# A change to a kernel

A Trainium2 kernel in raw Bass. Each change is traced through the code before it is run; then its result is given, and at the end why.

## The inputs

The reference program's inputs, by name, type and shape:

~~~text
x: float32 [32, 128, 128]
ctx_1024: float32 [32, 128, 128]
g_xattn: float32 [1]
g_ffn: float32 [1]
L0_xattn_W_q: float32 [16, 128, 8]
L0_xattn_W_k: float32 [16, 128, 8]
L0_xattn_W_v: float32 [16, 128, 8]
L0_xattn_W_o: float32 [128, 128]
L0_xattn_b_o: float32 [128]
L0_ffn_W1: float32 [512, 128]
L0_ffn_b1: float32 [512]
L0_ffn_W2: float32 [128, 512]
L0_ffn_b2: float32 [128]
~~~

## The kernel

This version passes the check below. Parts that the changes do not touch are left out, as marked.

~~~python
from contextlib import ExitStack
import concourse.bass as bass
from concourse import mybir
P = 128
D = 128
B = 32
H = 16
DK = D // H
FF = 4 * D
FC = FF // P
NPART = 3
PROD = NPART * NPART * DK
MROW = 96
QUAD = 4
UNITS = H // QUAD
PAIRS = H // 2
VW = 2 * DK + 1
BODY = 6
LEAD, LAG = 5, 4
RING = 6
FIRST = LAG + 1
LOOPS = (B - LEAD - 1 - FIRST) // BODY
LAST = FIRST + LOOPS * BODY
GROUP = 4
GROUPS = B // GROUP
XFIRST, XNEXT = 2, 8
LN_EPS = 1e-5
ALU = mybir.AluOpType
ACT = mybir.ActivationFunctionType
AX = mybir.AxisListType
F32 = mybir.dt.float32
BF16 = mybir.dt.bfloat16
assert BODY % RING == 0
def entry(T, m):
    return m if isinstance(T, int) else T * BODY + m
def live(T, m):
    return not isinstance(T, int) or 0 <= m < B
def steps(T, m, per=1, part=None):
    part = per if part is None else part
    if isinstance(T, int):
        return 0 if m < 0 else per * m + part if m < B else per * B
    assert per * m + part > 0
    return T * (BODY * per) + (per * m + part)
def after(eng, sem, T, m, per=1, part=None):
    value = steps(T, m, per, part)
    if not isinstance(value, int) or value > 0:
        eng.wait_ge(sem, value)
def transfers(T, m, ring, per=1):
    if isinstance(T, int):
        return 0 if m < 0 else 16 * per * (m // ring + 1)
    assert m // ring + 1 > 0
    return T * (16 * per * (BODY // ring)) + 16 * per * (m // ring + 1)
def landed(eng, sems, T, m, per=1):
    value = transfers(T, m, len(sems), per)
    if not isinstance(value, int) or value > 0:
        eng.wait_ge(sems[m % len(sems)], value)
def periods(eng, period):
    for n in range(-LEAD - 1, FIRST):
        period(0, n)
    with eng.Fori(0, LOOPS) as T:
        for n in range(FIRST, FIRST + BODY):
            period(T, n)
    for n in range(LAST, B + LAG):
        period(0, n)
def build(nc, x, ctxT, g_xattn, g_ffn, Wq, Wk, Wv, WoT, b_o, W1T, b1, W2T, b2, out, part_dram):
    with ExitStack() as es:
        def sb(name, shape, dt=F32):
            return es.enter_context(nc.sbuf_tensor(name, shape, dt))
        def ps(name, shape, dt=F32):
            return es.enter_context(nc.psum_tensor(name, shape, dt))
        def sem(name):
            return es.enter_context(nc.semaphore(name))
        xs = sb("xs", [P, B, D])
        ctx_sb = sb("ctx_sb", [D, RING, P])
        x2T = sb("x2T", [D, B * P])
        wq, wk, wv = sb("wq", [D, D]), sb("wk", [D, D]), sb("wv", [D, D])
        wo = sb("wo", [D, D])
        w1, w2 = sb("w1", [D, FF]), sb("w2", [P, FC * D])
        tern = sb("tern", [P, 2, FF])
        wsum = sb("wsum", [P, 2])
        wscale = sb("wscale", [P, 3, 2])
        b1_sb = sb("b1_sb", [P, FC])
        gate = sb("gate", [P, 2])
        tgate = sb("tgate", [P, 2])
        brow = sb("brow", [1, 2 * D])
        brest = sb("brest", [1, 2, 2 * D])
        bsplit = sb("bsplit", [1, NPART, 2 * D], BF16)
        bparts = sb("bparts", [NPART, 2 * D], BF16)
        ones3 = sb("ones3", [NPART, P], BF16)
        ones = sb("ones", [P, P])
# ... lines 91 to 93 left out
        st1 = sb("st1", [P, 2, 6])
        mv1 = sb("mv1", [P, 2, 2])
        nv1 = sb("nv1", [P, 2, 2])
# ... lines 97 to 99 left out
        parts = sb("parts", [P, 2, 2, NPART, P], BF16)
        rest = sb("rest", [P, 2, 2, P])
        qa = sb("qa", [P, RING, H, P], BF16)
        ka = sb("ka", [P, RING, H, P], BF16)
        va = sb("va", [P, RING, PAIRS, VW])
# ... lines 105 to 108 left out
        nT = sb("nT", [NPART * H, 2, P], BF16)
        probs = sb("probs", [P, 2, UNITS, QUAD * P])
        oT = sb("oT", [P, 2, 4 * P])
        rden = sb("rden", [P, 2, H])
        on = sb("on", [P, 2, D])
        onT = sb("onT", [D, 2, P])
        x2 = sb("x2", [P, 2, D])
        st2 = sb("st2", [P, 2, 6])
        mv2 = sb("mv2", [P, 2, 2])
        nv2 = sb("nv2", [P, 2, 2])
# ... lines 119 to 124 left out
        pO = ps("pO", [P, 4 * P])
        pR = ps("pR", [P, 4 * P])
        pA = ps("pA", [P, 4 * P])
        pB = ps("pB", [P, 4 * P])
        pAb = pA[:, :].bitcast(BF16)
        hbank = [pS[0], pS[1], pT[0], pT[1]]
        ybank = [pO, pR]
        x_in = [sem(f"x_in{i}") for i in range(3)]
        ctx_in = [sem(f"ctx_in{i}") for i in range(RING)]
        proj_in, w_in, small_in, bias_in = sem("proj_in"), sem("w_in"), sem("small_in"), sem("bias_in")
        parts_stored = [sem(f"parts_stored{i}") for i in range(3)]
        aug_loaded = [sem(f"aug_loaded{i}") for i in range(RING)]
        max_loaded = [sem(f"max_loaded{i}") for i in range(2)]
        out_stored = [sem(f"out_stored{i}") for i in range(2)]
        ident_zero, ident_made, identb_made, consts_made = (
            sem("ident_zero"), sem("ident_made"), sem("identb_made"), sem("consts_made"))
        pool_zero, dve_zero, krows_made = sem("pool_zero"), sem("dve_zero"), sem("krows_made")
        gates_made, bias_step, bias_split = sem("gates_made"), sem("bias_step"), sem("bias_split")
        wsum_made, wtotal_made, wstep, w_made = sem("wsum_made"), sem("wtotal_made"), sem("wstep"), sem("w_made")
        scored, keyed, pv_done = sem("scored"), sem("keyed"), sem("pv_done")
        o_turned, on_turned, wo_done = sem("o_turned"), sem("on_turned"), sem("wo_done")
        max_turned, xh_turned, projected, xh2_turned = sem("max_turned"), sem("xh_turned"), sem("projected"), sem("xh2_turned")
        reduced, bn1_done, mv1_done, stats1 = sem("reduced"), sem("bn1_done"), sem("mv1_done"), sem("stats1")
        xh_made, rest_made, rden_made, on_made = sem("xh_made"), sem("rest_made"), sem("rden_made"), sem("on_made")
        x2_made, bn2_done, mv2_done, stats2 = sem("x2_made"), sem("bn2_done"), sem("mv2_done"), sem("stats2")
        exped, max_copied, o_copied, on_copied = sem("exped"), sem("max_copied"), sem("o_copied"), sem("on_copied")
        xh_copied, v_copied, first_made, x2_kept, xh2_copied = (
            sem("xh_copied"), sem("v_copied"), sem("first_made"), sem("x2_kept"), sem("xh2_copied"))
        nsplit, max_split, rs1_made, mid_made, parts_made, rs2_made, xh2_made = (
            sem("nsplit"), sem("max_split"), sem("rs1_made"), sem("mid_made"), sem("parts_made"), sem("rs2_made"),
            sem("xh2_made"))
        hidden, gelued, y_done, res_made = sem("hidden"), sem("gelued"), sem("y_done"), sem("res_made")
        x_dram = x.rearrange("b s d -> s b d")
        out_dram = out.rearrange("(g b) s d -> g s b d", b=GROUP)
        block = es.enter_context(nc.Block())
        @block.sync
        def _(sp):
            def load_context(T, m):
                after(sp, projected, T, m - RING)
                sp.dma_start(ctx_sb[:, m % RING], ctxT[:, entry(T, m), :]).then_inc(ctx_in[m % RING], 16)
            edges = [0, XFIRST, XNEXT, B]
            for i in range(3):
                sp.dma_start(xs[:, edges[i]:edges[i + 1], :], x_dram[:, edges[i]:edges[i + 1], :]).then_inc(x_in[i], 16)
                if i == 0:
                    load_context(0, 0)
            sp.wait_ge(bias_split, 1)
            sp.dma_start(bparts[:, :], bsplit[:, :, :]).then_inc(bias_in, 16)
            sp.wait_ge(pool_zero, 1)
            sp.wait_ge(dve_zero, 1)
            def period(T, n):
                if live(T, n + LEAD + 1) and not (isinstance(T, int) and n == -LEAD - 1):
                    load_context(T, n + LEAD + 1)
                m = n + LEAD - 1
                if live(T, m):
                    slot, dslot = m % 2, m % 3
                    after(sp, parts_made, T, m)
                    sp.dma_start(part_dram[dslot].rearrange("w i r s -> r (w i) s"),
                                 parts[:, slot].rearrange("p w i s -> p (w i) s")).then_inc(parts_stored[dslot], 16)
                    landed(sp, parts_stored, T, m)
                    qsrc = part_dram[dslot, 0].rearrange("i (k h) s -> (i k) (h s)", k=DK)
                    ksrc = part_dram[dslot, 1].rearrange("j (k h) s -> k j (h s)", k=DK)
                    sp.dma_start(qa[0:PROD, m % RING], qsrc.unsqueeze(1).to_broadcast([NPART * DK, NPART, H * P])
                                 ).then_inc(aug_loaded[m % RING], 16)
                    for i in range(NPART):
                        rows = slice(i * NPART * DK, (i + 1) * NPART * DK)
                        sp.dma_start(ka[rows, m % RING], ksrc).then_inc(aug_loaded[m % RING], 16)
            periods(sp, period)
            def store(T, g):
                group = g if isinstance(T, int) else T * 2 + g
                sp.wait_ge(res_made, group + 1)
                sp.dma_start(out_dram[group], res[:, g % 2]).then_inc(out_stored[g % 2], 16)
            with sp.Fori(0, GROUPS // 2) as T:
                for g in range(2):
                    store(T, g)
            for g in range(2):
                sp.wait_ge(out_stored[g], 16 * (GROUPS // 2))
        @block.gpsimd
        def _(pool):
            pool.memset(ident[:, :], 0.0).then_inc(ident_zero, 1)
            pool.wait_ge(ident_zero, 1)
            pool.affine_select(out=ident[:, :], in_=ident[:, :], compare_op=ALU.not_equal, fill=1.0, base=0,
                               pattern=[[-1, P]], channel_multiplier=1).then_inc(ident_made, 1)
            pool.memset(zeros[:, :], 0.0).then_inc(consts_made, 1)
            pool.memset(npart[:, :, :, :], 0.0).then_inc(consts_made, 1)
            pool.memset(mhalf[:, :], -0.5).then_inc(consts_made, 1)
            pool.wait_ge(consts_made, 3)
            pool.memset(qa[64:P].rearrange("p r h s -> p (r h s)").bitcast(F32), 0.0).then_inc(pool_zero, 1)
            pool.wait_ge(pool_zero, 1)
            def period(T, n):
                m = n + 1
                if live(T, m):
                    s = m % 2
                    after(pool, reduced, T, m, UNITS)
                    after(pool, max_turned, T, m - 2)
                    pool.tensor_tensor(npart[:, s, 0], nmax[:, s], zeros[:, 0:H], ALU.add).then_inc(nsplit, 1)
                    after(pool, nsplit, T, m, 4, 1)
                    pool.tensor_tensor(nrest[:, s, 0], nmax[:, s], npart[:, s, 0], ALU.subtract).then_inc(nsplit, 1)
                    after(pool, nsplit, T, m, 4, 2)
                    pool.tensor_tensor(npart[:, s, 1], nrest[:, s, 0], zeros[:, 0:H], ALU.add).then_inc(nsplit, 1)
                    after(pool, nsplit, T, m, 4, 3)
                    pool.tensor_tensor(npart[:, s, 2], nrest[:, s, 0], npart[:, s, 1], ALU.subtract
                                       ).then_inc(nsplit, 1)
                m = n + LEAD - 1
                s = m % 2
                if live(T, m):
                    after(pool, rest_made, T, m)
                    landed(pool, parts_stored, T, m - 2)
                    pool.tensor_tensor(parts[:, s, :, 1], rest[:, s], zeros[:, :].rearrange("p (w s) -> p w s", w=2),
                                       ALU.add).then_inc(mid_made, 1)
                k = n - 3
                if live(T, k):
                    after(pool, stats2, T, k)
                    pool.tensor_tensor(rs2[:, k % 2:k % 2 + 1], nv2[:, k % 2, 1:2], mhalf[:, :], ALU.pow
                                       ).then_inc(rs2_made, 1)
                    after(pool, rs2_made, T, k)
                if live(T, m):
                    after(pool, mid_made, T, m)
                    pool.tensor_tensor(parts[:, s, :, 2], rest[:, s], parts[:, s, :, 1], ALU.subtract
                                       ).then_inc(parts_made, 1)
                if live(T, k):
                    pool.tensor_scalar(xh2[:, k % 2], x2[:, k % 2], nv2[:, k % 2, 0:1], rs2[:, k % 2:k % 2 + 1],
                                       ALU.add, ALU.mult).then_inc(xh2_made, 1)
                m = n + LEAD + 1
                if live(T, m):
                    s = m % 2
                    after(pool, stats1, T, m)
                    pool.tensor_tensor(rs1[:, s:s + 1], nv1[:, s, 1:2], mhalf[:, :], ALU.pow).then_inc(rs1_made, 1)
            periods(pool, period)
        @block.scalar
        def _(act):
            for dst, src in ((wq, Wq), (wk, Wk), (wv, Wv), (wo, WoT)):
                act.dma_start(dst[:, :], src).then_inc(proj_in, 16)
            act.dma_start(gate[:, 0:1], g_xattn.partition_broadcast(P)).then_inc(small_in, 16)
            act.dma_start(gate[:, 1:2], g_ffn.partition_broadcast(P)).then_inc(small_in, 16)
            act.dma_start(brow[:, 0:D], b_o).then_inc(small_in, 16)
            act.dma_start(brow[:, D:2 * D], b2).then_inc(small_in, 16)
            act.dma_start(b1_sb[:, :], b1).then_inc(small_in, 16)
            act.dma_start(w1[:, :], W1T).then_inc(w_in, 16)
            act.dma_start(w2[:, :].rearrange("p (c d) -> p c d", c=FC), W2T).then_inc(w_in, 16)
            act.wait_ge(small_in, 16 * 5)
            act.activation(tgate[:, :], gate[:, :], ACT.Tanh).then_inc(gates_made, 1)
            act.wait_ge(dve_zero, 1)
            act.wait_ge(pool_zero, 1)
            def exp(T, n, u):
                if not live(T, n):
                    return
                after(act, keyed, T, n, UNITS, u + 1)
                after(act, pv_done, T, n - 2, 2, u // 2 + 1)
                act.activation(probs[:, n % 2, u], pT[u % 2][:, :], ACT.Exp, scale=float(DK) ** -0.5
                               ).then_inc(exped, 1)
            def period(T, n):
                exp(T, n - 1, 2)
                m = n - 2
                if live(T, m):
                    after(act, pv_done, T, m, 2)
                    after(act, o_turned, T, m - 2)
                    act.copy(oT[:, m % 2], pO[:, :]).then_inc(o_copied, 1)
                exp(T, n - 1, 3)
                m = n + 1
                if live(T, m):
                    s = m % 2
                    after(act, max_turned, T, m)
                    landed(act, max_loaded, T, m - 2)
                    act.copy(nT[:, s], pAb[0:NPART * H, 0:P]).then_inc(max_copied, 1)
                    after(act, max_copied, T, m)
                    act.dma_start(qa[MROW:MROW + NPART, m % RING], nT[:, s]).then_inc(max_loaded[s], 16)
                exp(T, n, 0)
                m = n - 4
                if live(T, m):
                    after(act, xh2_turned, T, m)
                    e = entry(T, m)
                    act.copy(x2T[:, bass.ds(e * P, P)], pB[:, 0:P]).then_inc(xh2_copied, 1)
                m = n + LEAD
                if live(T, m):
                    after(act, xh_turned, T, m)
                    act.copy(xhT[:, m % 2], pA[:, 0:P]).then_inc(xh_copied, 1)
                m = n - 3
                if live(T, m):
                    after(act, x2_made, T, m)
                    act.copy(xs[:, entry(T, m), :], x2[:, m % 2]).then_inc(x2_kept, 1)
                exp(T, n, 1)
                m = n - 2
                if live(T, m):
                    after(act, on_turned, T, m)
                    act.copy(onT[:, m % 2], pB[:, 0:P]).then_inc(on_copied, 1)
                m = n + LEAD
                if live(T, m):
                    after(act, projected, T, m)
                    stored_before(act, T, m)
                    act.copy(parts[:, m % 2, :, 0], pA[:, 0:2 * P].rearrange("p (w s) -> p w s", w=2)
                             ).then_inc(first_made, 1)
                    after(act, pv_done, T, m - RING, 2)
                    vdst = va[:, m % RING].rearrange("p (b j) w -> p b j w", b=2)
                    vsrc = pA[:, 2 * P:3 * P].rearrange("p (b r j k) -> p b r j k", b=2, r=2, j=4)
                    for r in range(2):
                        act.copy(vdst[:, :, :, r * DK:(r + 1) * DK], vsrc[:, :, r]).then_inc(v_copied, 1)
            def stored_before(eng, T, m):
                landed(eng, parts_stored, T, m - 2)
            periods(act, period)
            def gelu(T, g):
                group = g if isinstance(T, int) else T * 2 + g
                for c in range(FC):
                    act.wait_ge(hidden, group * FC + (c + 1))
                    if not isinstance(T, int) or g >= 2:
                        act.wait_ge(y_done, group - 1)
                    act.activation(hT[:, g % 2, c], hbank[c][:, :], ACT.Gelu, bias=b1_sb[:, c:c + 1]
                                   ).then_inc(gelued, 1)
# ... lines 332 to 335 left out
                    gelu(T, g)
        @block.vector
        def _(dve):
            dve.memset(va[:, :, :, :], 1.0)
            dve.memset(pO[:, :], 0.0)
            dve.memset(ones3[:, :], 1.0)
            dve.memset(ones[:, :], 1.0)
            dve.memset(ka[64:P].rearrange("p r h s -> p (r h s)").bitcast(F32), 0.0).then_inc(krows_made, 1)
            dve.wait_ge(krows_made, 1)
            dve.memset(ka[MROW:MROW + NPART], 1.0).then_inc(dve_zero, 1)
            dve.wait_ge(ident_made, 1)
            dve.tensor_copy(identb[:, :], ident[:, :]).then_inc(identb_made, 1)
            def split_biases():
                dve.wait_ge(small_in, 16 * 5)
                dve.tensor_copy(bsplit[:, 0], brow[:, :]).then_inc(bias_step, 1)
                dve.wait_ge(bias_step, 1)
                dve.tensor_tensor(brest[:, 0], brow[:, :], bsplit[:, 0], ALU.subtract).then_inc(bias_step, 1)
                dve.wait_ge(bias_step, 2)
                dve.tensor_copy(bsplit[:, 1], brest[:, 0]).then_inc(bias_step, 1)
                dve.wait_ge(bias_step, 3)
                dve.tensor_tensor(bsplit[:, 2], brest[:, 0], bsplit[:, 1], ALU.subtract).then_inc(bias_split, 1)
            def weight_sums():
                dve.wait_ge(w_in, 32)
                for i, w in enumerate((w1, w2)):
                    ins = dve.tensor_reduce(wsum[:, i:i + 1], w[:, :], AX.X, ALU.add, apply_absolute_value=True)
                ins.then_inc(wsum_made, 1)
            def ternary():
                dve.wait_ge(wtotal_made, 1)
                dve.tensor_scalar(wscale[:, 0], pR[:, 0:2], 1.0 / (D * FF), 1e-8, ALU.mult, ALU.max).then_inc(wstep, 1)
                dve.wait_ge(wstep, 1)
                dve.tensor_scalar(wscale[:, 1], wscale[:, 0], 0.5, None, ALU.mult).then_inc(wstep, 1)
                dve.tensor_scalar(wscale[:, 2], wscale[:, 0], -0.5, None, ALU.mult).then_inc(wstep, 1)
                dve.wait_ge(wstep, 3)
                for i, w in enumerate((w1, w2)):
                    step = 3 + 3 * i
                    dve.tensor_scalar(tern[:, 0], w[:, :], wscale[:, 1, i:i + 1], None, ALU.is_gt).then_inc(wstep, 1)
                    dve.wait_ge(wstep, step + 1)
                    dve.scalar_tensor_tensor(out=tern[:, 1], in0=w[:, :], scalar=wscale[:, 2, i:i + 1],
                                             in1=tern[:, 0], op0=ALU.is_lt, op1=ALU.subtract).then_inc(wstep, 1)
                    dve.wait_ge(wstep, step + 2)
                    dve.tensor_tensor(tern[:, 0], w[:, :], tern[:, 1], ALU.add).then_inc(wstep, 1)
                    dve.wait_ge(wstep, step + 3)
                    dve.tensor_tensor(w[:, :], w[:, :], tern[:, 0], ALU.subtract).then_inc(w_made, 1)
                    dve.wait_ge(w_made, i + 1)
            def row_max(T, m, u):
                if not live(T, m):
                    return
                after(dve, scored, T, m, UNITS, u + 1)
                if u == 0:
                    after(dve, nsplit, T, m - 2, 4)
                dve.tensor_reduce(nmax[:, m % 2, u * QUAD:(u + 1) * QUAD],
                                  pS[u % 2][:, :].rearrange("p (h s) -> p h s", h=QUAD), AX.X, ALU.max,
                                  negate=True).then_inc(reduced, 1)
            def aggregate(T, m, st, mv, nv, agg, done):
                s = m % 2
                dve.bn_aggr(mv[:, s], st[:, s]).then_inc(agg, 1)
                after(dve, agg, T, m)
                dve.tensor_scalar(nv[:, s, 0:1], mv[:, s, 0:1], -1.0, None, ALU.mult)
                dve.tensor_scalar(nv[:, s, 1:2], mv[:, s, 1:2], LN_EPS, None, ALU.add).then_inc(done, 1)
            def period(T, n):
                row_max(T, n + 2, 0)
                m = n + LEAD - 1
                if live(T, m):
                    s = m % 2
                    after(dve, first_made, T, m)
                    after(dve, v_copied, T, m, 2)
                    after(dve, parts_made, T, m - 2)
                    dve.tensor_tensor(rest[:, s], pA[:, 0:2 * P].rearrange("p (w s) -> p w s", w=2),
                                      parts[:, s, :, 0], ALU.subtract).then_inc(rest_made, 1)
                row_max(T, n + 2, 1)
                m = n + LEAD
                if live(T, m):
                    after(dve, rs1_made, T, m)
                    after(dve, xh_turned, T, m - 2)
                    dve.tensor_scalar(xh[:, m % 2], xs[:, entry(T, m), :], nv1[:, m % 2, 0:1], rs1[:, m % 2:m % 2 + 1],
                                      ALU.add, ALU.mult).then_inc(xh_made, 1)
                m = n - 3
                if live(T, m):
                    s = m % 2
                    after(dve, wo_done, T, m)
                    after(dve, xh2_made, T, m - 2)
                    after(dve, x2_kept, T, m - 2)
                    dve.scalar_tensor_tensor(out=x2[:, s], in0=pB[:, 0:P], scalar=tgate[:, 0:1],
                                             in1=xs[:, entry(T, m), :], op0=ALU.mult, op1=ALU.add).then_inc(x2_made, 1)
                    after(dve, x2_made, T, m)
                    dve.bn_stats(st2[:, s], x2[:, s]).then_inc(bn2_done, 1)
                    after(dve, bn2_done, T, m)
                row_max(T, n + 2, 2)
                if live(T, m):
                    aggregate(T, m, st2, mv2, nv2, mv2_done, stats2)
                m = n - 2
                if live(T, m):
                    s = m % 2
                    after(dve, o_turned, T, m)
                    for b in range(2):
                        den = pR[:, b * 2 * P + 2 * DK:b * 2 * P + 2 * DK + 2 * (P - DK)]
                        den = den.rearrange("p (r c) -> p r c", r=2)[:, :, 0:P - DK]
                        den = den[:, :, 0:97:32]
                        dve.reciprocal(rden[:, s, b * 8:(b + 1) * 8].rearrange("p (r j) -> p r j", r=2), den
                                       ).then_inc(rden_made, 1)
                    after(dve, rden_made, T, m, 2)
                    dve.tensor_tensor(on[:, s].rearrange("p (h k) -> p h k", h=H),
                                      pR[:, :].rearrange("p (h c) -> p h c", h=H)[:, :, 0:DK],
                                      rden[:, s].unsqueeze(2).to_broadcast([P, H, DK]), ALU.mult
                                      ).then_inc(on_made, 1)
                m = n + LEAD + 1
                if live(T, m):
                    if isinstance(T, int) and m in (0, XFIRST, XNEXT):
                        dve.wait_ge(x_in[(0, XFIRST, XNEXT).index(m)], 16)
                    dve.bn_stats(st1[:, m % 2], xs[:, entry(T, m), :]).then_inc(bn1_done, 1)
                    after(dve, bn1_done, T, m)
                row_max(T, n + 2, 3)
                if live(T, m):
                    aggregate(T, m, st1, mv1, nv1, mv1_done, stats1)
                if isinstance(T, int) and n == -4:
                    split_biases()
                    weight_sums()
                if isinstance(T, int) and n == -3:
                    dve.wait_ge(gates_made, 1)
                    ternary()
            periods(dve, period)
            def residual(T, g):
                group = g if isinstance(T, int) else T * 2 + g
                dve.wait_ge(y_done, group + 1)
                if not isinstance(T, int):
                    dve.wait_ge(out_stored[g], T * 16)
                dve.scalar_tensor_tensor(out=res[:, g], in0=ybank[g][:, :].rearrange("p (b d) -> p b d", b=GROUP),
                                         scalar=tgate[:, 1:2], in1=xs[:, bass.ds(group * GROUP, GROUP), :],
                                         op0=ALU.mult, op1=ALU.add).then_inc(res_made, 1)
            dve.wait_ge(x2_kept, B)
            residual(0, 0)
# ... lines 467 to 470 left out
        @block.tensor
        def _(pe):
            pe.wait_ge(ident_made, 1)
            pe.wait_ge(identb_made, 1)
            pe.wait_ge(consts_made, 3)
            pe.wait_ge(dve_zero, 1)
            pe.wait_ge(proj_in, 16 * 4)
            def scores(T, n, u):
                if not live(T, n):
                    return
                if u == 0:
                    landed(pe, aug_loaded, T, n, 1 + NPART)
                after(pe, reduced, T, n if u >= 2 else n - 1, UNITS, (u - 2) % UNITS + 1)
                for j in range(QUAD):
                    h = u * QUAD + j
                    mm = pe.matmul(pS[u % 2][:, j * P:(j + 1) * P], qa[0:MROW, n % RING, h], ka[0:MROW, n % RING, h],
                                   start=True, stop=True)
                mm.then_inc(scored, 1)
            def keyed_scores(T, n, u):
                if not live(T, n):
                    return
                if u == 0:
                    landed(pe, max_loaded, T, n)
                after(pe, exped, T, n if u >= 2 else n - 1, UNITS, (u - 2) % UNITS + 1)
                for j in range(QUAD):
                    h = u * QUAD + j
                    mm = pe.matmul(pT[u % 2][:, j * P:(j + 1) * P], ka[:, n % RING, h], qa[:, n % RING, h],
                                   start=True, stop=True)
                mm.then_inc(keyed, 1)
            def probs_v(T, n, b):
                if not live(T, n):
                    return
                after(pe, exped, T, n, UNITS, 2 * b + 2)
                if b == 0:
                    after(pe, v_copied, T, n, 2)
                    after(pe, o_copied, T, n - 1)
                for j in range(4):
                    pr = probs[:, n % 2, 2 * b:2 * b + 2, j * P:(j + 1) * P]
# ... lines 509 to 511 left out
            def turn_o(T, n):
                if not live(T, n):
                    return
                after(pe, o_copied, T, n)
                after(pe, on_made, T, n - 1)
                for b in range(2):
                    for r in range(2):
                        at = b * 2 * P + r * (P - DK)
                        mm = pe.transpose(pR[:, at:at + P], oT[:, n % 2, (2 * b + r) * P:(2 * b + r + 1) * P], ident[:, :])
                mm.then_inc(o_turned, 1)
            def turn_on(T, n):
                if not live(T, n):
                    return
                after(pe, on_made, T, n)
                after(pe, xh2_copied, T, n - 2)
                pe.transpose(pB[:, 0:P], on[:, n % 2], ident[:, :]).then_inc(on_turned, 1)
            def project_out(T, n):
                if not live(T, n):
                    return
                after(pe, on_copied, T, n)
                if isinstance(T, int) and n == 0:
                    pe.wait_ge(bias_in, 16)
                pe.matmul(pB[:, 0:P], onT[:, n % 2], wo[:, :], start=True, stop=False)
                pe.matmul(pB[:, 0:P], ones3[:, :], bparts[:, 0:D], start=False, stop=True).then_inc(wo_done, 1)
            def turn_xh2(T, n):
                if not live(T, n):
                    return
                after(pe, xh2_made, T, n)
                after(pe, x2_made, T, n + 1)
                after(pe, xh2_copied, T, n - 1)
                pe.transpose(pB[:, 0:P], xh2[:, n % 2], ident[:, :]).then_inc(xh2_turned, 1)
            def turn_max(T, n):
                if not live(T, n):
                    return
                after(pe, nsplit, T, n, 4)
                after(pe, rest_made, T, n + 3)
                after(pe, max_copied, T, n - 1)
                pe.transpose(pAb[:, 0:P], npart[:, n % 2].rearrange("p i h -> p (i h)"), identb[:, :]
                             ).then_inc(max_turned, 1)
            def turn_xh(T, n):
                if not live(T, n):
                    return
                after(pe, xh_made, T, n)
                after(pe, rest_made, T, n - 1)
                after(pe, max_copied, T, n - 4)
                pe.transpose(pA[:, 0:P], xh[:, n % 2], ident[:, :]).then_inc(xh_turned, 1)
            def project(T, n):
                if not live(T, n):
                    return
                after(pe, xh_copied, T, n)
                landed(pe, ctx_in, T, n)
                ctx_n = ctx_sb[:, n % RING]
                pe.matmul(pA[:, 0:P], wq[:, :], xhT[:, n % 2], start=True, stop=True)
                pe.matmul(pA[:, P:2 * P], wk[:, :], ctx_n, start=True, stop=True)
                pe.matmul(pA[:, 2 * P:3 * P], ctx_n, wv[:, :], start=True, stop=True).then_inc(projected, 1)
            def period(T, n):
                scores(T, n + 2, 0)
                keyed_scores(T, n - 1, 2)
                project_out(T, n - 3)
                scores(T, n + 2, 1)
                keyed_scores(T, n - 1, 3)
                probs_v(T, n - 1, 0)
                turn_o(T, n - 2)
                turn_max(T, n + 1)
                scores(T, n + 2, 2)
                keyed_scores(T, n, 0)
                turn_xh2(T, n - 4)
                turn_xh(T, n + LEAD)
                scores(T, n + 2, 3)
                keyed_scores(T, n, 1)
                turn_on(T, n - 2)
                probs_v(T, n - 1, 1)
                project(T, n + LEAD)
                if isinstance(T, int) and n == -4:
                    pe.wait_ge(wsum_made, 1)
                    pe.matmul(pR[:, 0:2], ones[:, :], wsum[:, :], start=True, stop=True).then_inc(wtotal_made, 1)
            periods(pe, period)
            def up(T, g):
# ... lines 590 to 596 left out
                for c in range(FC):
                    if not isinstance(T, int) or g >= 1:
                        pe.wait_ge(gelued, (group - 1) * FC + (c + 1))
                    pe.matmul(hbank[c][:, :], w1[:, c * P:(c + 1) * P], x2T[:, bass.ds(group * GROUP * P, GROUP * P)],
                              start=True, stop=True).then_inc(hidden, 1)
            def down(T, g):
                group = g if isinstance(T, int) else T * 2 + g
                pe.wait_ge(gelued, (group + 1) * FC)
                if not isinstance(T, int) or g >= 2:
                    pe.wait_ge(res_made, group - 1)
                for b in range(GROUP):
                    to = ybank[g % 2][:, b * D:(b + 1) * D]
# ... lines 609 to 626 left out
def kernel(**inputs):
    import numpy as np
    import concourse.bacc as bacc
    from concourse.bass_utils import run_bass_kernel_spmd
    a = {k: np.asarray(v) for k, v in inputs.items()}
    laid = {
        "x": a["x"],
        "ctxT": a["ctx_1024"].transpose(2, 0, 1),
        "g_xattn": a["g_xattn"], "g_ffn": a["g_ffn"],
        "Wq": a["L0_xattn_W_q"].transpose(1, 2, 0).reshape(D, D),
        "Wk": a["L0_xattn_W_k"].transpose(1, 2, 0).reshape(D, D),
        "Wv": a["L0_xattn_W_v"].transpose(1, 0, 2).reshape(D, D),
        "WoT": a["L0_xattn_W_o"].T,
        "b_o": a["L0_xattn_b_o"].reshape(1, D),
        "W1T": a["L0_ffn_W1"].T,
        "b1": a["L0_ffn_b1"].reshape(FC, P).T,
        "W2T": a["L0_ffn_W2"].T.reshape(FC, P, D).transpose(1, 0, 2),
        "b2": a["L0_ffn_b2"].reshape(1, D),
    }
    nc = bacc.Bacc("TRN2", target_bir_lowering=False, num_devices=1)
    arrays, aps = {}, []
    for name, v in laid.items():
        arrays[name] = np.ascontiguousarray(v)
        aps.append(nc.dram_tensor(name, arrays[name].shape, F32, kind="ExternalInput").ap())
    out = nc.dram_tensor("out", (B, P, D), F32, kind="ExternalOutput").ap()
    part_dram = nc.dram_tensor("part_dram", (3, 2, NPART, P, P), BF16, kind="Internal").ap()
# ... lines 653 to 656 left out
~~~

## The check

Each version is built for the chip and then run in the instruction-level simulator with its race detector on. The run must end, and the outputs must be finite and agree with the reference within bounds. A version can fail by a data race, a semaphore race, a deadlock, NaN or inf, wrong values, a read of memory that it has not written, or a refusal by the build. The simulator fills memory that was never written with NaN and refuses most reads of bytes that still belong to an earlier tile.

## Change 1, to the kernel above

~~~diff
--- before.py
+++ after.py
@@ -23,14 +23,16 @@
 LAST = FIRST + LOOPS * BODY
 GROUP = 4
 GROUPS = B // GROUP
+CTX = 3
 XFIRST, XNEXT = 2, 8
 LN_EPS = 1e-5
+TWO_ONES = 1 + 0x3F80 / 2 ** 23
 ALU = mybir.AluOpType
 ACT = mybir.ActivationFunctionType
 AX = mybir.AxisListType
 F32 = mybir.dt.float32
 BF16 = mybir.dt.bfloat16
-assert BODY % RING == 0
+assert BODY % RING == 0 and BODY % (2 * CTX) == 0 and B % CTX == CTX - 1
 def entry(T, m):
     return m if isinstance(T, int) else T * BODY + m
 def live(T, m):
@@ -62,7 +64,7 @@
             period(T, n)
     for n in range(LAST, B + LAG):
         period(0, n)
-def build(nc, x, ctxT, g_xattn, g_ffn, Wq, Wk, Wv, WoT, b_o, W1T, b1, W2T, b2, out, part_dram):
+def build(nc, x, ctxT, W_attn, W_ffn, gates, biases, out, part_dram):
     with ExitStack() as es:
         def sb(name, shape, dt=F32):
             return es.enter_context(nc.sbuf_tensor(name, shape, dt))
@@ -71,15 +73,15 @@
         def sem(name):
             return es.enter_context(nc.semaphore(name))
         xs = sb("xs", [P, B, D])
-        ctx_sb = sb("ctx_sb", [D, RING, P])
+        ctx_sb = sb("ctx_sb", [D, 2 * CTX, P])
         x2T = sb("x2T", [D, B * P])
-        wq, wk, wv = sb("wq", [D, D]), sb("wk", [D, D]), sb("wv", [D, D])
-        wo = sb("wo", [D, D])
-        w1, w2 = sb("w1", [D, FF]), sb("w2", [P, FC * D])
+        w_attn = sb("w_attn", [D, 4, D])
+        wq, wk, wv, wo = (w_attn[:, i] for i in range(4))
+        w_ffn = sb("w_ffn", [P, 2 * FF + FC])
+        w1, w2, b1_sb = w_ffn[:, 0:FF], w_ffn[:, FF:2 * FF], w_ffn[:, 2 * FF:]
         tern = sb("tern", [P, 2, FF])
         wsum = sb("wsum", [P, 2])
         wscale = sb("wscale", [P, 3, 2])
-        b1_sb = sb("b1_sb", [P, FC])
         gate = sb("gate", [P, 2])
         tgate = sb("tgate", [P, 2])
         brow = sb("brow", [1, 2 * D])
@@ -130,7 +132,7 @@
         hbank = [pS[0], pS[1], pT[0], pT[1]]
         ybank = [pO, pR]
         x_in = [sem(f"x_in{i}") for i in range(3)]
-        ctx_in = [sem(f"ctx_in{i}") for i in range(RING)]
+        ctx_in = [sem(f"ctx_in{i}") for i in range(2)]
         proj_in, w_in, small_in, bias_in = sem("proj_in"), sem("w_in"), sem("small_in"), sem("bias_in")
         parts_stored = [sem(f"parts_stored{i}") for i in range(3)]
         aug_loaded = [sem(f"aug_loaded{i}") for i in range(RING)]
@@ -138,7 +140,8 @@
         out_stored = [sem(f"out_stored{i}") for i in range(2)]
         ident_zero, ident_made, identb_made, consts_made = (
             sem("ident_zero"), sem("ident_made"), sem("identb_made"), sem("consts_made"))
-        pool_zero, dve_zero, krows_made = sem("pool_zero"), sem("dve_zero"), sem("krows_made")
+        q_pad, k_pad = sem("q_pad"), sem("k_pad")
+        va_made, pO_made = sem("va_made"), sem("pO_made")
         gates_made, bias_step, bias_split = sem("gates_made"), sem("bias_step"), sem("bias_split")
         wsum_made, wtotal_made, wstep, w_made = sem("wsum_made"), sem("wtotal_made"), sem("wstep"), sem("w_made")
         scored, keyed, pv_done = sem("scored"), sem("keyed"), sem("pv_done")
@@ -160,26 +163,25 @@
         @block.sync
         def _(sp):
             def load_context(T, m):
-                after(sp, projected, T, m - RING)
-                sp.dma_start(ctx_sb[:, m % RING], ctxT[:, entry(T, m), :]).then_inc(ctx_in[m % RING], 16)
+                after(sp, projected, T, m - CTX - 1)
+                first, group = max(m, 0), (m + 1) // CTX
+                slot = (first + 1) % (2 * CTX)
+                count = m + CTX - first
+                sp.dma_start(ctx_sb[:, slot:slot + count], ctxT[:, bass.ds(entry(T, first), count), :]
+                             ).then_inc(ctx_in[group % 2], 16)
             edges = [0, XFIRST, XNEXT, B]
             for i in range(3):
-                sp.dma_start(xs[:, edges[i]:edges[i + 1], :], x_dram[:, edges[i]:edges[i + 1], :]).then_inc(x_in[i], 16)
-                if i == 0:
-                    load_context(0, 0)
-            sp.wait_ge(bias_split, 1)
-            sp.dma_start(bparts[:, :], bsplit[:, :, :]).then_inc(bias_in, 16)
-            sp.wait_ge(pool_zero, 1)
-            sp.wait_ge(dve_zero, 1)
+                part = slice(edges[i], edges[i + 1])
+                sp.dma_start(xs[:, part, :], x_dram[:, part, :]).then_inc(x_in[i], 16)
+                if i < 2:
+                    load_context(0, i * CTX - 1)
             def period(T, n):
-                if live(T, n + LEAD + 1) and not (isinstance(T, int) and n == -LEAD - 1):
-                    load_context(T, n + LEAD + 1)
-                m = n + LEAD - 1
-                if live(T, m):
-                    slot, dslot = m % 2, m % 3
-                    after(sp, parts_made, T, m)
-                    sp.dma_start(part_dram[dslot].rearrange("w i r s -> r (w i) s"),
-                                 parts[:, slot].rearrange("p w i s -> p (w i) s")).then_inc(parts_stored[dslot], 16)
+                m = n + LEAD - 2
+                if live(T, m):
+                    if isinstance(T, int) and m < RING:
+                        sp.wait_ge(q_pad, m + 1)
+                        sp.wait_ge(k_pad, m + 1)
+                    dslot = m % 3
                     landed(sp, parts_stored, T, m)
                     qsrc = part_dram[dslot, 0].rearrange("i (k h) s -> (i k) (h s)", k=DK)
                     ksrc = part_dram[dslot, 1].rearrange("j (k h) s -> k j (h s)", k=DK)
@@ -188,6 +190,20 @@
                     for i in range(NPART):
                         rows = slice(i * NPART * DK, (i + 1) * NPART * DK)
                         sp.dma_start(ka[rows, m % RING], ksrc).then_inc(aug_loaded[m % RING], 16)
+                m = n + 1
+                if live(T, m):
+                    after(sp, max_copied, T, m)
+                    sp.dma_start(qa[MROW:MROW + NPART, m % RING], nT[:, m % 2]).then_inc(max_loaded[m % 2], 16)
+                m = n + LEAD - 1
+                if live(T, m):
+                    after(sp, parts_made, T, m)
+                    sp.dma_start(part_dram[m % 3].rearrange("w i r s -> r (w i) s"),
+                                 parts[:, m % 2].rearrange("p w i s -> p (w i) s")).then_inc(parts_stored[m % 3], 16)
+                if live(T, n + LEAD + CTX) and (n + LEAD) % CTX == CTX - 1:
+                    load_context(T, n + LEAD + CTX)
+                if isinstance(T, int) and n == -3:
+                    sp.wait_ge(bias_split, 1)
+                    sp.dma_start(bparts[:, :], bsplit[:, :, :]).then_inc(bias_in, 16)
             periods(sp, period)
             def store(T, g):
                 group = g if isinstance(T, int) else T * 2 + g
@@ -208,9 +224,12 @@
             pool.memset(npart[:, :, :, :], 0.0).then_inc(consts_made, 1)
             pool.memset(mhalf[:, :], -0.5).then_inc(consts_made, 1)
             pool.wait_ge(consts_made, 3)
-            pool.memset(qa[64:P].rearrange("p r h s -> p (r h s)").bitcast(F32), 0.0).then_inc(pool_zero, 1)
-            pool.wait_ge(pool_zero, 1)
             def period(T, n):
+                m = n + LEAD + 1
+                if isinstance(T, int) and m < RING:
+                    after(pool, rs1_made, T, m - 1)
+                    pool.memset(qa[64:P, m].rearrange("p h s -> p (h s)").bitcast(F32), 0.0).then_inc(q_pad, 1)
+                    pool.wait_ge(q_pad, m + 1)
                 m = n + 1
                 if live(T, m):
                     s = m % 2
@@ -252,19 +271,13 @@
             periods(pool, period)
         @block.scalar
         def _(act):
-            for dst, src in ((wq, Wq), (wk, Wk), (wv, Wv), (wo, WoT)):
-                act.dma_start(dst[:, :], src).then_inc(proj_in, 16)
-            act.dma_start(gate[:, 0:1], g_xattn.partition_broadcast(P)).then_inc(small_in, 16)
-            act.dma_start(gate[:, 1:2], g_ffn.partition_broadcast(P)).then_inc(small_in, 16)
-            act.dma_start(brow[:, 0:D], b_o).then_inc(small_in, 16)
-            act.dma_start(brow[:, D:2 * D], b2).then_inc(small_in, 16)
-            act.dma_start(b1_sb[:, :], b1).then_inc(small_in, 16)
-            act.dma_start(w1[:, :], W1T).then_inc(w_in, 16)
-            act.dma_start(w2[:, :].rearrange("p (c d) -> p c d", c=FC), W2T).then_inc(w_in, 16)
-            act.wait_ge(small_in, 16 * 5)
+            act.dma_start(w_attn[:, :, :], W_attn).then_inc(proj_in, 16)
+            act.dma_start(gate[:, :], gates.partition_broadcast(P)).then_inc(small_in, 16)
+            act.dma_start(brow[:, :], biases).then_inc(small_in, 16)
+            act.dma_start(w_ffn[:, :], W_ffn).then_inc(w_in, 16)
+            act.wait_ge(small_in, 16 * 2)
             act.activation(tgate[:, :], gate[:, :], ACT.Tanh).then_inc(gates_made, 1)
-            act.wait_ge(dve_zero, 1)
-            act.wait_ge(pool_zero, 1)
+            act.wait_ge(va_made, 1)
             def exp(T, n, u):
                 if not live(T, n):
                     return
@@ -286,8 +299,6 @@
                     after(act, max_turned, T, m)
                     landed(act, max_loaded, T, m - 2)
                     act.copy(nT[:, s], pAb[0:NPART * H, 0:P]).then_inc(max_copied, 1)
-                    after(act, max_copied, T, m)
-                    act.dma_start(qa[MROW:MROW + NPART, m % RING], nT[:, s]).then_inc(max_loaded[s], 16)
                 exp(T, n, 0)
                 m = n - 4
                 if live(T, m):
@@ -314,10 +325,8 @@
                     act.copy(parts[:, m % 2, :, 0], pA[:, 0:2 * P].rearrange("p (w s) -> p w s", w=2)
                              ).then_inc(first_made, 1)
                     after(act, pv_done, T, m - RING, 2)
-                    vdst = va[:, m % RING].rearrange("p (b j) w -> p b j w", b=2)
-                    vsrc = pA[:, 2 * P:3 * P].rearrange("p (b r j k) -> p b r j k", b=2, r=2, j=4)
-                    for r in range(2):
-                        act.copy(vdst[:, :, :, r * DK:(r + 1) * DK], vsrc[:, :, r]).then_inc(v_copied, 1)
+                    act.copy(va[:, m % RING, :, 0:2 * DK],
+                             pA[:, 2 * P:3 * P].rearrange("p (j w) -> p j w", j=PAIRS)).then_inc(v_copied, 1)
             def stored_before(eng, T, m):
                 landed(eng, parts_stored, T, m - 2)
             periods(act, period)
@@ -336,17 +345,12 @@
                     gelu(T, g)
         @block.vector
         def _(dve):
-            dve.memset(va[:, :, :, :], 1.0)
-            dve.memset(pO[:, :], 0.0)
-            dve.memset(ones3[:, :], 1.0)
-            dve.memset(ones[:, :], 1.0)
-            dve.memset(ka[64:P].rearrange("p r h s -> p (r h s)").bitcast(F32), 0.0).then_inc(krows_made, 1)
-            dve.wait_ge(krows_made, 1)
-            dve.memset(ka[MROW:MROW + NPART], 1.0).then_inc(dve_zero, 1)
+            dve.memset(ones3[:, :], 1.0).then_inc(identb_made, 1)
+            dve.memset(va[:, :, :, :], 1.0).then_inc(va_made, 1)
             dve.wait_ge(ident_made, 1)
             dve.tensor_copy(identb[:, :], ident[:, :]).then_inc(identb_made, 1)
             def split_biases():
-                dve.wait_ge(small_in, 16 * 5)
+                dve.wait_ge(small_in, 16 * 2)
                 dve.tensor_copy(bsplit[:, 0], brow[:, :]).then_inc(bias_step, 1)
                 dve.wait_ge(bias_step, 1)
                 dve.tensor_tensor(brest[:, 0], brow[:, :], bsplit[:, 0], ALU.subtract).then_inc(bias_step, 1)
@@ -355,7 +359,9 @@
                 dve.wait_ge(bias_step, 3)
                 dve.tensor_tensor(bsplit[:, 2], brest[:, 0], bsplit[:, 1], ALU.subtract).then_inc(bias_split, 1)
             def weight_sums():
-                dve.wait_ge(w_in, 32)
+                dve.wait_ge(w_in, 16)
+                dve.memset(ones[:, :], 1.0)
+                dve.memset(pO[:, :], 0.0).then_inc(pO_made, 1)
                 for i, w in enumerate((w1, w2)):
                     ins = dve.tensor_reduce(wsum[:, i:i + 1], w[:, :], AX.X, ALU.add, apply_absolute_value=True)
                 ins.then_inc(wsum_made, 1)
@@ -386,19 +392,27 @@
                 dve.tensor_reduce(nmax[:, m % 2, u * QUAD:(u + 1) * QUAD],
                                   pS[u % 2][:, :].rearrange("p (h s) -> p h s", h=QUAD), AX.X, ALU.max,
                                   negate=True).then_inc(reduced, 1)
-            def aggregate(T, m, st, mv, nv, agg, done):
-                s = m % 2
-                dve.bn_aggr(mv[:, s], st[:, s]).then_inc(agg, 1)
-                after(dve, agg, T, m)
-                dve.tensor_scalar(nv[:, s, 0:1], mv[:, s, 0:1], -1.0, None, ALU.mult)
-                dve.tensor_scalar(nv[:, s, 1:2], mv[:, s, 1:2], LN_EPS, None, ALU.add).then_inc(done, 1)
+            def statistics(T, k, m):
+                if live(T, k):
+                    dve.bn_aggr(mv2[:, k % 2], st2[:, k % 2]).then_inc(mv2_done, 1)
+                if live(T, m):
+                    dve.bn_aggr(mv1[:, m % 2], st1[:, m % 2]).then_inc(mv1_done, 1)
+                for e, mv, nv, agg, done in ((k, mv2, nv2, mv2_done, stats2), (m, mv1, nv1, mv1_done, stats1)):
+                    if live(T, e):
+                        after(dve, agg, T, e)
+                        dve.tensor_scalar(nv[:, e % 2, 0:1], mv[:, e % 2, 0:1], -1.0, None, ALU.mult)
+                        dve.tensor_scalar(nv[:, e % 2, 1:2], mv[:, e % 2, 1:2], LN_EPS, None, ALU.add
+                                          ).then_inc(done, 1)
             def period(T, n):
+                m = n + LEAD + 1
+                if isinstance(T, int) and m < RING:
+                    dve.memset(ka[64:P, m].rearrange("p h s -> p (h s)").bitcast(F32), TWO_ONES).then_inc(k_pad, 1)
                 row_max(T, n + 2, 0)
                 m = n + LEAD - 1
                 if live(T, m):
                     s = m % 2
                     after(dve, first_made, T, m)
-                    after(dve, v_copied, T, m, 2)
+                    after(dve, v_copied, T, m)
                     after(dve, parts_made, T, m - 2)
                     dve.tensor_tensor(rest[:, s], pA[:, 0:2 * P].rearrange("p (w s) -> p w s", w=2),
                                       parts[:, s, :, 0], ALU.subtract).then_inc(rest_made, 1)
@@ -412,6 +426,8 @@
                 m = n - 3
                 if live(T, m):
                     s = m % 2
+                    if isinstance(T, int) and m == 0:
+                        dve.wait_ge(gates_made, 1)
                     after(dve, wo_done, T, m)
                     after(dve, xh2_made, T, m - 2)
                     after(dve, x2_kept, T, m - 2)
@@ -421,19 +437,14 @@
                     dve.bn_stats(st2[:, s], x2[:, s]).then_inc(bn2_done, 1)
                     after(dve, bn2_done, T, m)
                 row_max(T, n + 2, 2)
-                if live(T, m):
-                    aggregate(T, m, st2, mv2, nv2, mv2_done, stats2)
                 m = n - 2
                 if live(T, m):
                     s = m % 2
                     after(dve, o_turned, T, m)
-                    for b in range(2):
-                        den = pR[:, b * 2 * P + 2 * DK:b * 2 * P + 2 * DK + 2 * (P - DK)]
-                        den = den.rearrange("p (r c) -> p r c", r=2)[:, :, 0:P - DK]
-                        den = den[:, :, 0:97:32]
-                        dve.reciprocal(rden[:, s, b * 8:(b + 1) * 8].rearrange("p (r j) -> p r j", r=2), den
-                                       ).then_inc(rden_made, 1)
-                    after(dve, rden_made, T, m, 2)
+                    den = pR[:, :].rearrange("p (b c) -> p b c", b=2)[:, :, 2 * DK:2 * P]
+                    den = den.rearrange("p b (r c) -> p b r c", r=2)[:, :, :, 0:97:32]
+                    dve.reciprocal(rden[:, s].rearrange("p (b r j) -> p b r j", b=2, r=2), den).then_inc(rden_made, 1)
+                    after(dve, rden_made, T, m)
                     dve.tensor_tensor(on[:, s].rearrange("p (h k) -> p h k", h=H),
                                       pR[:, :].rearrange("p (h c) -> p h c", h=H)[:, :, 0:DK],
                                       rden[:, s].unsqueeze(2).to_broadcast([P, H, DK]), ALU.mult
@@ -445,13 +456,11 @@
                     dve.bn_stats(st1[:, m % 2], xs[:, entry(T, m), :]).then_inc(bn1_done, 1)
                     after(dve, bn1_done, T, m)
                 row_max(T, n + 2, 3)
-                if live(T, m):
-                    aggregate(T, m, st1, mv1, nv1, mv1_done, stats1)
+                statistics(T, n - 3, n + LEAD + 1)
                 if isinstance(T, int) and n == -4:
                     split_biases()
                     weight_sums()
                 if isinstance(T, int) and n == -3:
-                    dve.wait_ge(gates_made, 1)
                     ternary()
             periods(dve, period)
             def residual(T, g):
@@ -471,10 +480,8 @@
         @block.tensor
         def _(pe):
             pe.wait_ge(ident_made, 1)
-            pe.wait_ge(identb_made, 1)
-            pe.wait_ge(consts_made, 3)
-            pe.wait_ge(dve_zero, 1)
-            pe.wait_ge(proj_in, 16 * 4)
+            pe.wait_ge(identb_made, 2)
+            pe.wait_ge(proj_in, 16)
             def scores(T, n, u):
                 if not live(T, n):
                     return
@@ -502,7 +509,9 @@
                     return
                 after(pe, exped, T, n, UNITS, 2 * b + 2)
                 if b == 0:
-                    after(pe, v_copied, T, n, 2)
+                    if isinstance(T, int) and n == 0:
+                        pe.wait_ge(pO_made, 1)
+                    after(pe, v_copied, T, n)
                     after(pe, o_copied, T, n - 1)
                 for j in range(4):
                     pr = probs[:, n % 2, 2 * b:2 * b + 2, j * P:(j + 1) * P]
@@ -559,8 +568,10 @@
                 if not live(T, n):
                     return
                 after(pe, xh_copied, T, n)
-                landed(pe, ctx_in, T, n)
-                ctx_n = ctx_sb[:, n % RING]
+                if n == 0 or n % CTX == CTX - 1:
+                    landed_group = (n + 1) // CTX
+                    pe.wait_ge(ctx_in[landed_group % 2], T * 16 * (BODY // (2 * CTX)) + 16 * (landed_group // 2 + 1))
+                ctx_n = ctx_sb[:, (n + 1) % (2 * CTX)]
                 pe.matmul(pA[:, 0:P], wq[:, :], xhT[:, n % 2], start=True, stop=True)
                 pe.matmul(pA[:, P:2 * P], wk[:, :], ctx_n, start=True, stop=True)
                 pe.matmul(pA[:, 2 * P:3 * P], ctx_n, wv[:, :], start=True, stop=True).then_inc(projected, 1)
@@ -629,19 +640,19 @@
     import concourse.bacc as bacc
     from concourse.bass_utils import run_bass_kernel_spmd
     a = {k: np.asarray(v) for k, v in inputs.items()}
+    W_attn = [a["L0_xattn_W_" + w].transpose(1, 2, 0).reshape(D, D) for w in "qk"]
+    W_attn.append(a["L0_xattn_W_v"].reshape(2, 2, 4, D, DK).transpose(3, 0, 2, 1, 4).reshape(D, D))
+    W_attn.append(a["L0_xattn_W_o"].T)
     laid = {
         "x": a["x"],
         "ctxT": a["ctx_1024"].transpose(2, 0, 1),
-        "g_xattn": a["g_xattn"], "g_ffn": a["g_ffn"],
-        "Wq": a["L0_xattn_W_q"].transpose(1, 2, 0).reshape(D, D),
-        "Wk": a["L0_xattn_W_k"].transpose(1, 2, 0).reshape(D, D),
-        "Wv": a["L0_xattn_W_v"].transpose(1, 0, 2).reshape(D, D),
-        "WoT": a["L0_xattn_W_o"].T,
-        "b_o": a["L0_xattn_b_o"].reshape(1, D),
-        "W1T": a["L0_ffn_W1"].T,
-        "b1": a["L0_ffn_b1"].reshape(FC, P).T,
-        "W2T": a["L0_ffn_W2"].T.reshape(FC, P, D).transpose(1, 0, 2),
-        "b2": a["L0_ffn_b2"].reshape(1, D),
+        "W_attn": np.stack(W_attn, 1),
+        "W_ffn": np.concatenate([
+            a["L0_ffn_W1"].T,
+            a["L0_ffn_W2"].T.reshape(FC, P, D).transpose(1, 0, 2).reshape(P, FF),
+            a["L0_ffn_b1"].reshape(FC, P).T], 1),
+        "gates": np.concatenate([a["g_xattn"], a["g_ffn"]]),
+        "biases": np.concatenate([a["L0_xattn_b_o"], a["L0_ffn_b2"]]).reshape(1, 2 * D),
     }
     nc = bacc.Bacc("TRN2", target_bir_lowering=False, num_devices=1)
     arrays, aps = {}, []
~~~

### Trace

1. The diff, hunk by hunk.
 - Constants: `CTX = 3`, `TWO_ONES`, a longer assert. `build` takes packed weights, gates and biases.
 - Buffers: `ctx_sb` has 6 slots. `w_attn` and `w_ffn` replace seven tensors. `ctx_in` falls from 6 semaphores to 2. `q_pad`, `k_pad`, `va_made` and `pO_made` are new, and `pool_zero`, `dve_zero` and `krows_made` go.
 - Sync: context loads in groups of three, two of them up front and the rest in `period`. The part loads move a period later, the `qa` row-96 DMA comes here from scalar, and `bparts` moves to n = -3.
 - Pool: `qa` padding is written per slot.
 - Scalar: fewer loads, one `va` copy, `va_made` awaited.
 - Vector: `ka` padding per slot, `ones` and `pO` memsets moved, `statistics` merged, one `reciprocal`, `gates_made` moved.
 - PE: `identb_made` 2, `proj_in` 16, `pO_made`, new `ctx_in` waits and slots.
 - Host: packed layouts.

2. `TWO_ONES` is 0x3F800000 + 0x3F80, so its bits are 0x3F803F80, two bf16 ones. `ka` rows 72..95 and 99..127 then hold ones, where the `qa` rows are 0, so the products are 0. Rows 96..98 hold ones, as before. Rows 64..71 are overwritten by the load of rows 48..71, after `sp.wait_ge(k_pad, m + 1)`. The values are right.

3. Can the padding waits deadlock? Pool writes slot m in period n = m-6, after its own `rs1_made` value m, which was produced at the end of period n-1. SP needs slot m in period m-3. Both pads are written three periods earlier, so nothing circular arises. `qa` row 96 is written by SP after it has waited for `q_pad`.

4. Does the moved SP order starve PE? In period n SP loads parts of n+3, stored in period n-1. PE needs n+2 in period n, loaded by SP in n-1. The row-96 DMA waits `max_copied` for n+1, which needs scores of n+1 and `rest_made` of n+4, and neither needs a later SP instruction. For ring reuse, `parts_made(m)` depends on `projected(m)`, issued in PE period m-5 after `keyed_scores` unit 3 of m-6. The tensor page has MATMULs complete in program order, so slot m-6 is free.

5. `nT` reuse: the next copy waits `max_loaded` for m-2, and SP waits `max_copied` before the DMA. `proj_in` 16 matches one DMA, `small_in` 32 matches two, and `w_in` 16 matches one.

6. `den`: columns 16..255 of each 256-column half give 240 = 2 x 120, and 0:97:32 gives 4. The old code reached the same columns. The output is 2 x 2 x 4 = 16, and `rden_made` gets one per entry, matching the new wait. V packing: host order (b, j, r, k) matches `va[..., 0:2*DK]` with pair index b*4+j.

7. `statistics` issues both `bn_aggr` instructions, then waits each aggregate's count before its readers. `ternary` reads no `tgate`, and the first reader at m = 0 now waits `gates_made`. `pO` is zeroed before `pO_made`, and PE waits for that at n = 0. `ones` precedes the reductions that raise `wsum_made` on the same engine. The `probs_v` body is partly left out and is not judged.

8. Context loads up front. For i = 0, `load_context(0, -1)`: first 0, group 0, slot 1, count 2, entries 0 and 1, `ctx_in[0]` += 16. For i = 1, `load_context(0, 2)`: `after` gets m-4 = -2, so no wait; first 2, group 1, slot 3, count 3, entries 2..4, `ctx_in[1]` += 16.

9. Which load does `period` issue first? `periods` starts at `-LEAD - 1` = -6. The guard is `live(T, n + LEAD + CTX) and (n + LEAD) % CTX == CTX - 1`. At n = -6, n+LEAD = -1, and Python's -1 % 3 is 2, equal to CTX-1. `live(0, 2)` is true. So `load_context(0, 2)` runs again: slot 3, count 3, entries 2..4, `ctx_in[1]` += 16. The old guard excluded n = -LEAD-1; the new one has no such exclusion.

10. Is anything between the two issues a wait? After the up-front load of group 1 comes only the third `xs` DMA. In period -6 the values m = -3, -5 and -2 are all not live, so no wait is emitted. The duplicate's own `after(projected, -2)` emits none. Both DMAs write `ctx_sb[:, 3:6]`, in flight together. The Trainium skill's DMA page says that two DMAs through the same queue are not ordered and only the full completion semaphore orders them. The equal contents do not create an order.

11. The readers. PE at entry 2 has landed_group 1 and waits `ctx_in[1]` >= 16. Two DMAs now supply 32. The value 16 can be made of partial increments of both, and even after the first has landed the second may still be writing slots 3..5 while the matmul reads them. For group 3 (entry 8) the wait is 16 * (3 // 2 + 1) = 32, already met by the duplicate, so this wait no longer makes PE wait for the real load of entries 8..10.

12. Do the other groups hold? n = -3 loads m = 5 after `projected` 2, into slots 0..2. n = 0 loads m = 8 after `projected` 5, into slots 3..5. In the loop, T = 1, n = 5 is entry 11, group 4: wait 16 + 32 = 48, and `ctx_in[0]` has had groups 0, 2 and 4. The last load is at T = 2, n = 9, entries 29..31. Only the n = -6 repeat is wrong, and it leaves `ctx_in[1]` 16 ahead throughout.

13. Weighing. The repeated write of `ctx_sb` slots 3..5 is certain and comes at the start of the program, before any reader. The ambiguous `ctx_in[1]` wait is the same fault seen later at PE. The expected first report is two unordered accesses to `ctx_sb`, with a semaphore race as the closest alternative.

Verdict before the run: it fails with a data race (chance of passing: 4 in 100).

### Result

The version failed with a data race.

~~~text
RaceCondition: Single-core race (core 0)
WRITE(ctx_sb) without proper synchronization with prior op WRITE(ctx_sb) that updates ctx_in1 to 16, but this WRITE only waited on ctx_in1 >= 0. Both are SDMA packets (numbered per (queue, engine) ring, over the whole run, in the order their producers registered them): prior is packets on HWDGE queue of SP (qSPDynamicHW) engines 0,1,2,3,4,5,6,7,8,9,10,11,12,13,14,15 (#3 on engine 0); current is packets on HWDGE queue of SP (qSPDynamicHW) engines 0,1,2,3,4,5,6,7,8,9,10,11,12,13,14,15 (#4 on engine 0): same ring (engine 0), but no packet from #3 up to (not including) #4 carries DMB or WB, and a  [cut]
Prior Instruction I-55 :  SP DMACopy out=[dt.float32@ctx_sb_set+384:[[768, 128], [1, 384]]] in=[dt.float32@ctxT_set+256:[[4096, 128], [1, 384]]] queue=qSPDynamicHW mode=Copy oob_is_err=True cce_op=AluOpType.bypass single_packet=False ant_dge_precooked=True  update:S[ctx_in1]+=16
Current Instruction I-57 :  SP DMACopy out=[dt.float32@ctx_sb_set+384:[[768, 128], [1, 384]]] in=[dt.float32@ctxT_set+256:[[4096, 128], [1, 384]]] queue=qSPDynamicHW mode=Copy oob_is_err=True cce_op=AluOpType.bypass single_packet=False ant_dge_precooked=True  update:S[ctx_in1]+=16
~~~

## Trying a fix

Steps 9 and 10 found it: I-55 is the up-front `load_context(0, 2)`, and I-57, packet #4 after #3, is its repeat at n = -6, both on `ctx_in1`. The ring text is cut. The new guard in `period` must skip that period, keeping `ctx_in` counts exact.

~~~diff
--- before.py
+++ after.py
@@ -200,5 +200,5 @@
                     sp.dma_start(part_dram[m % 3].rearrange("w i r s -> r (w i) s"),
                                  parts[:, m % 2].rearrange("p w i s -> p (w i) s")).then_inc(parts_stored[m % 3], 16)
-                if live(T, n + LEAD + CTX) and (n + LEAD) % CTX == CTX - 1:
+                if n + LEAD > 0 and live(T, n + LEAD + CTX) and (n + LEAD) % CTX == CTX - 1:
                     load_context(T, n + LEAD + CTX)
                 if isinstance(T, int) and n == -3:
~~~

Only n = -6 has n + LEAD below 1 and passes the old guard, so only the repeat goes. Groups 0 and 1 come up front, group 2 at n = -3, group 3 at n = 0, and every `ctx_in` wait then equals the loads supplied. Slot reuse follows `projected`. The risk is a second fault hidden behind this early report, in the later part loads, the padding or the left-out lines; the recount of the printed waits finds none. Chance of passing: 86 in 100.

The patched version passed the check.

The pass confirms that the early load in the periods was the fault and that the recounted `ctx_in` waits hold in the simulator; the patched version was not run on a chip. The waits in the left-out lines could not be recounted from the page; for those lines only the pass speaks. The patch cures the fault: `n + LEAD > 0` removes the n = -6 load alone, adds no wait and gives up neither an overlap nor a part of the change. No other printed load needs the same mend.

## Why change 1 failed

By the Trainium skill's DMA page, sharing a ring does not order two writes; a wait for the earlier DMA's full completion does. Before the change, the exclusion of the first period kept the up-front load single.

On a chip the two writes carry equal bytes, but partial increments of both could meet PE's first wait, and the surplus 16 would already meet the `ctx_in[1]` wait for entries 8..10. Whether a chip run would read stale slots was not run.

The trace in hindsight. The forecast was right, and by the real cause. Steps 9 and 10 decided it.

Step 12 is false in "T = 1, n = 5 is entry 11". The loop runs periods 5..10, so `project` gets n from 10 to 15 there. Entry 11 is T = 0, n = 11, landed_group 4, and the wait is 16 * 3 = 48. The 48 stands.

The result confirms the duplicate pair. The early `ctx_in[1]` count of step 11 comes from the same load and is gone from the patched version. That version's pass also agrees, in the simulator, with what steps 2, 3 and 6 found on padding, V packing and `den`. Step 7 left `probs_v` unjudged.

To carry over. When a prefetch is moved partly ahead of a software-pipelined loop, evaluate the loop's guard at the first indices of the prologue too, negative ones included, and check that no group already issued is loaded again, unless the second load is ordered against the first and its readers and is counted in the waits.
